# A change to a kernel

A Trainium2 kernel in raw Bass. Each change is traced through the code before it is run; then its result is given, and at the end why.

## The inputs

From the reference program:

~~~python
kernel_name = 'mk_xattn_ffn_d4_seqx_r8_385ab8'
~~~

The reference program's inputs, by name, type and shape:

~~~text
x: float32 [4, 512, 128]
ctx_1024: float32 [4, 32, 128]
mask_BxSxS2_ik1: int32 [4, 512, 32]
mask_BxS2_bk0: bool [4, 32]
L0_xattn_Wq: float32 [128, 128]
L0_xattn_bq: float32 [128]
L0_xattn_Wk: float32 [128, 128]
L0_xattn_bk: float32 [128]
L0_xattn_Wv: float32 [128, 128]
L0_xattn_bv: float32 [128]
L0_xattn_Wo: float32 [128, 128]
L0_xattn_bo: float32 [128]
L0_ffn_w_router: float32 [8, 128]
L0_ffn_w_gate: float32 [256, 128]
L0_ffn_w_down: float32 [8, 128, 256]
L1_xattn_Wq: float32 [128, 128]
L1_xattn_bq: float32 [128]
L1_xattn_Wk: float32 [128, 128]
L1_xattn_bk: float32 [128]
L1_xattn_Wv: float32 [128, 128]
L1_xattn_bv: float32 [128]
L1_ffn_Wg: float32 [128, 8]
L1_ffn_Ws1: float32 [128, 256]
L1_ffn_Ws3: float32 [128, 256]
L1_ffn_Ws2: float32 [256, 128]
L1_ffn_We1: float32 [8, 128, 256]
L1_ffn_We3: float32 [8, 128, 256]
L1_ffn_We2: float32 [8, 256, 128]
L2_xattn_q_w: float32 [128, 128]
L2_xattn_q_b: float32 [128]
L2_xattn_kv_w: float32 [128, 256]
L2_xattn_kv_b: float32 [256]
L2_xattn_proj_w: float32 [128, 128]
L2_xattn_proj_b: float32 [128]
L2_ffn_ln1_g: float32 [128]
L2_ffn_ln1_b: float32 [128]
L2_ffn_w1: float32 [512, 128]
L2_ffn_b1: float32 [512]
L2_ffn_ln2_g: float32 [512]
L2_ffn_ln2_b: float32 [512]
L2_ffn_w2: float32 [128, 512]
L2_ffn_b2: float32 [128]
L3_xattn_w_q: float32 [128, 128]
L3_xattn_b_q: float32 [128]
L3_xattn_w_k: float32 [128, 128]
L3_xattn_b_k: float32 [128]
L3_xattn_w_v: float32 [128, 128]
L3_xattn_b_v: float32 [128]
L3_xattn_w_o: float32 [128, 128]
L3_xattn_b_o: float32 [128]
L3_ffn_Wg: float32 [128, 12]
L3_ffn_Wup: float32 [12, 128, 512]
L3_ffn_bup: float32 [12, 512]
L3_ffn_Wdown: float32 [12, 512, 128]
L3_ffn_bdown: float32 [12, 128]
~~~

## The kernel

This version passes the check below. Parts that the changes do not touch are left out, as marked.

~~~python
import concourse.bass as bass
import numpy as np
from concourse import mybir
from contextlib import ExitStack
F32 = mybir.dt.float32
F16 = mybir.dt.float16
BF16 = mybir.dt.bfloat16
I32 = mybir.dt.int32
U32 = mybir.dt.uint32
U8 = mybir.dt.uint8
ALU = mybir.AluOpType
ACT = mybir.ActivationFunctionType
AX = mybir.AxisListType.X
P = 128
BATCHES, SEQ, KEYS = 4, 512, 32
TILES = SEQ // P
NTILES = BATCHES * TILES
HEADS, DEPTH = 16, 8
QUADS = 4
VCOLS = 36
E0, E1, E3 = 8, 8, 12
# ... lines 22 to 27 stand in the diff
MAGIC = float(0x5F3759DF)
W_GATE = 0
W_DOWN0 = W_GATE + 256
W_1 = W_DOWN0 + 2 * E0 * P
W_3 = W_1 + S1 * 256
W_2 = W_3 + S1 * 256
W_UP = W_2 + S1 * 256
W_DOWN3 = W_UP + E3 * 512
W_COLS = W_DOWN3 + E3 * 512
PIECE = 384
PIECES = W_COLS // PIECE
PIECES_L0 = -(-W_1 // PIECE)
PIECES_L1 = -(-W_UP // PIECE)
Q, K, V, O = 0, 1, 2, 3
ATT_AT = {0: 0, 1: 4, 2: 7, 3: 11}
C_BQ = {0: 0, 1: 2, 2: 4, 3: 6}
C_BK = {0: 1, 1: 3, 2: 5, 3: 7}
C_G1, C_B1, C_G2, C_B2, C_BUP = 8, 9, 10, 14, 18
C_COLS = C_BUP + 4 * E3
R_BV = {0: 0, 1: 128, 2: 256, 3: 384}
R_COLS = 512
B_O = {0: 0, 2: 128, 3: 256}
B_2, B_1 = 384, 512
B_COLS = 1024
K_ID, K_TRI, K_HEAD, K_QUAD, K_IOTA = 0, 128, 256, 272, 276
K_COLS = K_IOTA + 12
STAGES = 8
LN_COUNT = 16
class Chain:
    def __init__(self, eng, sem, per, rnd):
        self.eng, self.sem, self.per, self.rnd, self.at = eng, sem, per, rnd, 0
    def then(self, ins, between=None):
        self.at += 1
        ins.then_inc(self.sem, 1)
        if between:
            between()
        self.eng.wait_ge(self.sem, self.rnd * self.per + self.at)
    def done(self):
        assert self.at == self.per, (self.at, self.per)
def bcast(ap, axis, count):
    shape = list(ap.shape)
    shape.insert(axis, count)
    return ap.unsqueeze(axis).to_broadcast(shape)
def build(nc, x, ctx, attw, cols, rows, biases, router, moe_w, mlp_w, bdown, mask1, mask2, consts, out):
    stack = ExitStack()
    with stack:
        def sb(name, shape, dt=F32):
            return stack.enter_context(nc.sbuf_tensor(name, shape, dt))
        def sem(name):
            return stack.enter_context(nc.semaphore(name))
        def sems(prefix, *names):
            return {n: sem(f"{prefix}_{n}") for n in names}
        X = sb("X", [P, NTILES, P])
        ctxT = sb("ctxT", [P, BATCHES, QUADS, KEYS])
        aw = sb("aw", [P, 15, P])
        col = sb("col", [P, C_COLS])
        row = sb("row", [P, R_COLS])
        bias16 = sb("bias16", [1, 2, B_COLS], F16)
        wr = sb("wr", [P, E0 + E1 + E3])
        raw = [sb(f"raw{i}", [P, PIECE]) for i in range(2)]
        scaled = [sb(f"scaled{i}", [P, PIECE]) for i in range(2)]
        scale64 = sb("scale64", [P, 1])
        WH = sb("WH", [P, W_COLS], F16)
        WL = sb("WL", [P, W_COLS], F16)
        mw = sb("mw", [P, 2, 512])
        bd = sb("bd", [E3, P])
# ... lines 94 to 101 left out
        ones16 = sb("ones16", [P, P], F16)
        ones = sb("ones", [P, P])
        onesb = sb("onesb", [1, P], BF16)
        m2b = sb("m2b", [1, BATCHES, HEADS, KEYS], BF16)
        kT = sb("kT", [P, 4, BATCHES, KEYS])
        kbd02 = sb("kbd02", [P, BATCHES, HEADS, KEYS])
        kbd = {0: kbd02, 2: kbd02, 3: sb("kbd3", [P, BATCHES, HEADS, KEYS])}
        vbd = {l: sb(f"vbd{l}", [P, BATCHES, QUADS, VCOLS]) for l in (0, 2, 3)}
        v1 = sb("v1", [KEYS, BATCHES, P])
        xn = sb("xn", [P, TILES, P])
        xnT = sb("xnT", [P, SEQ])
        xh = sb("xh", [P, BATCHES, SEQ], F16)
        xl = sb("xl", [P, BATCHES, SEQ], F16)
        qT = sb("qT", [P, SEQ])
        big = sb("big", [P, 2, 4, SEQ])
        sub = [big[:, 0, j, :].rearrange("p (h k) -> p h k", k=KEYS) for j in range(2)]
        prob = [big[:, 0, 2 + j, :] for j in range(2)]
        probT = [big[:, 1, j, :].rearrange("p (c t) -> p c t", t=P) for j in range(2)]
        hh = sb("hh", [P, 2, 4, SEQ], F16)
        hl = sb("hl", [P, 2, 4, SEQ], F16)
        mx = sb("mx", [P, 2, HEADS])
        rinv = sb("rinv", [P, QUADS, 4])
        o = sb("o", [P, TILES, P])
        vrep = o
        oT = sb("oT", [P, SEQ])
        cwT = oT[0:E3, :]
        p1T = oT[0:KEYS, :]
        norm_x, norm_h = ({"stats": sb(f"stats_{i}", [P, TILES, 6]), "mean": sb(f"mean_{i}", [P, TILES]),
                           "var": sb(f"var_{i}", [P, TILES]), "rstd": sb(f"rstd_{i}", [P, TILES]),
                           "tmp": sb(f"tmp_{i}", [P, TILES])} for i in "xh")
        gate = sb("gate", [P, TILES, 12])
        logit3 = sb("logit3", [P, TILES, 12])
        gexp = sb("gexp", [P, TILES, 12])
        gtmp = sb("gtmp", [P, TILES, 12])
        pick = sb("pick", [P, TILES, 12])
        top = sb("top", [P, TILES, 8])
        topi = sb("topi", [P, TILES, 8], U32)
        gsum = sb("gsum", [P, TILES])
        gden = sb("gden", [P, TILES])
        gmax = sb("gmax", [P, TILES])
        mask16 = sb("mask16", [P, TILES, E0], F16)
        before = sb("before", [P, TILES + 1, E0], F16)
        cw = sb("cw", [P, TILES, 12])
        acc = o
        bias32 = big[0:1, 1, 2:4, :].rearrange("p a b -> p (a b)")
        inv1 = mx[:, 0, 0:TILES]
        allow, penal, s1a, s1b = (big[:, 1, 2, i * P:(i + 1) * P].rearrange("p (t k) -> p t k", k=KEYS)
                                  for i in range(4))
        qsum = sb("qsum", [P, 2])
        qs = sb("qs", [P, 4, 2])
        wq = mw
        pb = [stack.enter_context(nc.psum_tensor(f"pb{i}", [P, 512], F32)) for i in range(8)]
        hl_f = [hl[:, j, 0:2, :].bitcast(F32).rearrange("p a b -> p (a b)").rearrange("p (c t) -> p c t", t=P)
                for j in range(2)]
        ld = sems("ld", "first", "x0", "rows", "x", "att", "small", "const", "mlp", "m1", "m2", "bd", "stored")
        ld_w = [sem(f"ld_w{i}") for i in range(2)]
        w = sems("w", "raw_used")
        pre = sems("pre", "bias", "kT_mm", "kT", "v_mm", "v", "const", "kbd", "vbd", "dve", "abs", "abs_mm", "quant")
        shared = ("ln", "xn", "xT_mm", "xT", "q_mm", "q", "scores", "subbed", "exped", "pT_mm", "pT", "av",
                  "dve", "x")
        many = ("dve2", "normed", "oT_mm", "oT", "proj")
        heads_sems = sems("heads", *shared, *many)
        A = {0: heads_sems, 1: sems("single", *shared), 2: heads_sems, 3: heads_sems}
# ... lines 165 to 171 stand in the diff
        XADD = {"a0": (A[0]["x"], 1, 0), "f0": (F[0]["x"], 1, 0), "a1": (A[1]["x"], 1, 0), "f1": (F[1]["x"], 1, 0),
                "a2": (A[2]["x"], 1, ROUND0[2]), "f2": (M["x"], 1, 0), "a3": (A[3]["x"], 1, ROUND0[3]),
                "f3": (F[3]["x"], 1, 0)}
        SET = {"a0": (A[0], 0), "f0": (F[0], 0), "a1": (A[1], 0), "f1": (F[1], 0), "a2": (A[2], ROUND0[2]),
               "f2": (M, 0), "a3": (A[3], ROUND0[3]), "f3": (F[3], 0)}
        NEXT = {"a0": "f0", "f0": "a1", "a1": "f1", "f1": "a2", "a2": "f2", "f2": "a3", "a3": "f3", "f3": None}
        def following(stage, b, more):
            return (stage, b + 1) if more else (NEXT[stage], 0)
        ORDER = ["a0", "f0", "a1", "f1", "a2", "f2", "a3", "f3"]
        def stage_wait(eng, stage, b):
            n = ORDER.index(stage)
            if n == 0:
                eng.wait_ge(ld["x"], 16)
            else:
                s, k, done = XADD[ORDER[n - 1]]
                eng.wait_ge(s, (b + 1) * k + done)
        def last_stage_wait(eng, b):
            s, k, done = XADD[ORDER[STAGES - 1]]
            eng.wait_ge(s, (b + 1) * k + done)
        def place(e):
            return (0, AT_LAST) if e == S1 - 1 else (e % 2, 0)
        @block.sync
        def _(sp):
            xt = x.rearrange("(t p) d -> p t d", p=P)
            sp.dma_start(ctxT[:, :, :, :], ctx).then_inc(ld["first"], 16)
            sp.dma_start(aw[:, 0:4, :], attw[:, 0:4, :]).then_inc(ld["first"], 16)
            sp.dma_start(X[:, 0:TILES, :], xt[:, 0:TILES, :]).then_inc(ld["x0"], 16)
            sp.dma_start(col[:, :], cols).then_inc(ld["first"], 16)
            sp.dma_start(kc[:, :], consts).then_inc(ld["const"], 16)
            sp.dma_start(row[:, :], rows.to_broadcast([P, R_COLS])).then_inc(ld["rows"], 16)
            sp.dma_start(aw[:, 4:15, :], attw[:, 4:15, :]).then_inc(ld["att"], 16)
            sp.dma_start(bias32, biases).then_inc(ld["rows"], 16)
            sp.dma_start(X[:, TILES:NTILES, :], xt[:, TILES:NTILES, :]).then_inc(ld["x"], 16)
            sp.dma_start(wr[:, :], router).then_inc(ld["small"], 16)
            for n in range(PIECES):
                if n >= 2:
                    sp.wait_ge(w["raw_used"], n - 1)
                if n == PIECES_L0:
                    sp.dma_start(mw[:, :, :], mlp_w).then_inc(ld["mlp"], 16)
                    sp.dma_start(m1[:, :, :], mask1.rearrange("(t p) k -> p t k", p=P)).then_inc(ld["m1"], 16)
                    sp.dma_start(m2[:, :, :], mask2).then_inc(ld["m2"], 16)
                    sp.dma_start(bd[:, :], bdown).then_inc(ld["bd"], 16)
                sp.dma_start(raw[n % 2][:, :], moe_w[:, n * PIECE:(n + 1) * PIECE]).then_inc(ld_w[n % 2], 16)
            for b in range(BATCHES):
                last_stage_wait(sp, b)
                sp.dma_start(out[b * SEQ:(b + 1) * SEQ, :].rearrange("(t p) d -> p t d", p=P),
                             X[:, b * TILES:(b + 1) * TILES, :]).then_inc(ld["stored"], 16)
            sp.wait_ge(ld["stored"], 16 * BATCHES)
        @block.gpsimd
        def _(pool):
            nc.gpsimd.memset(ones[:, :], 1.0).then_inc(pre["const"], 1)
            nc.gpsimd.memset(ones16[:, :], 1.0).then_inc(pre["const"], 1)
            nc.gpsimd.memset(onesb[:, :], 1.0).then_inc(pre["const"], 1)
            pool.wait_ge(ld["const"], 16)
            nc.gpsimd.tensor_copy(tri16[:, :], kc[:, K_TRI:K_TRI + P]).then_inc(pre["const"], 1)
            nc.gpsimd.memset(before[:, 0, :], 0.0).then_inc(pre["const"], 1)
            nc.gpsimd.memset(scale64[:, :], WSCALE).then_inc(pre["const"], 1)
            pool.wait_ge(pre["const"], 6)
            def keys_apart(l):
                pool.wait_ge(pre["kT"], l + 1)
                for b in range(BATCHES):
                    ins = nc.gpsimd.tensor_tensor(kbd[l][:, b, :, :], bcast(kT[:, l, b, :], 1, HEADS),
# ... lines 234 to 252 left out
            with pool.Fori(0, BATCHES) as b:
                for e in range(S1):
                    j, at = place(e)
                    pool.wait_ge(s["hh"], 2 * (S1 * b + e) + 2)
                    nc.gpsimd.tensor_tensor(hl[:, j, at:at + 2, :], big[:, j, at:at + 2, :], hh[:, j, at:at + 2, :],
                                            ALU.subtract).then_inc(s["split"], 1)
        @block.scalar
        def _(act):
            A_ = nc.scalar.activation
            act.wait_ge(ld["first"], 48)
            def key_copy(l):
                act.wait_ge(pre["kT_mm"], l + 1)
                A_(kT[:, l, :, :], pb[l % 2][:, 0:P].rearrange("p (b k) -> p b k", k=KEYS), ACT.Identity,
                   bias=col[:, C_BK[l]:C_BK[l] + 1]).then_inc(pre["kT"], 1)
# ... lines 267 to 274 left out
            def query(stage, b):
                if stage is not None and stage[0] == "a":
# ... lines 277 to 279 left out
                    A_(qT[:, :], pb[6][:, :], ACT.Identity, bias=col[:, C_BQ[l]:C_BQ[l] + 1]).then_inc(s["q"], 1)
# ... lines 281 to 334 left out
                    if not left:
                        route_exp(1, 0)
                with act.Fori(0, BATCHES - 2) as b:
                    body(b, 2)
                body(BATCHES - 2, 1)
                body(BATCHES - 1, 0)
            def route_exp(l, b):
                s = F[l]
                if l == 1:
                    act.wait_ge(s["route_mm"], b + 1)
                    A_(gexp[:, :, 0:E1], pb[6][:, 0:TILES * E1].rearrange("p (t e) -> p t e", e=E1), ACT.Exp,
                       scale=-1.0).then_inc(s["gexp"], 1)
                else:
                    n = E0 if l == 0 else E3
                    act.wait_ge(s["diff"], b + 1)
                    A_(gexp[:, :, 0:n], gate[:, :, 0:n], ACT.Exp).then_inc(s["gexp"], 1)
            def moe0():
                s = F[0]
                def hidden(b, first=False):
                    for c in range(2):
                        act.wait_ge(s["up"], 2 * b + c + 1)
                        A_(big[:, 0, c, :], pb[c][:, :], ACT.Silu, scale=1.0 / WSCALE).then_inc(s["act"], 1)
                    act.wait_ge(s["act"], 2 * b + 2)
                    if not first:
                        act.wait_ge(s["down"], TILES * b)
                    A_(hh[:, 0, 0:2, :], big[:, 0, 0:2, :], ACT.Copy).then_inc(s["hh"], 1)
                def body(b, more):
                    turned(*following("f0", b, more))
                    query(*following("f0", b, more))
                    if more:
                        route_exp(0, b + 1)
                        hidden(b + 1)
                hidden(0, first=True)
                with act.Fori(0, BATCHES - 1) as b:
                    body(b, True)
                body(BATCHES - 1, False)
            def moe1():
                s = F[1]
                def hidden(b, e, j, at=0):
                    g = S1 * b + e
                    for c in range(2):
                        act.wait_ge(s["up"], 4 * g + 2 * c + 1)
                        A_(big[:, j, at + c, :], pb[c][:, :], ACT.Silu, scale=1.0 / WSCALE).then_inc(s["act"], 1)
                    for c in range(2):
                        act.wait_ge(s["prod"], 2 * g + c + 1)
                        A_(hh[:, j, at + c, :], big[:, j, at + c, :], ACT.Copy).then_inc(s["hh"], 1)
                def pair(b, p, at=0):
                    hidden(b, 2 * p + 1, 1)
                    hidden(b, 2 * p + 2, 0, at)
                def body(b, more):
                    with act.Fori(0, 2) as p:
                        pair(b, p)
                    turned(*following("f1", b, more))
                    pair(b, 2)
                    query(*following("f1", b, more))
                    if more:
                        route_exp(1, b + 1)
                    pair(b, 3, AT_LAST)
                    if more:
                        hidden(b + 1, 0, 0)
                hidden(0, 0, 0)
                with act.Fori(0, BATCHES - 1) as b:
                    body(b, True)
# ... lines 398 to 410 stand in the diff
                def copy_cwT(b):
                    act.wait_ge(s["cwT_mm"], b + 1)
                    A_(cwT[:, :], pb[7][0:E3, :], ACT.Copy).then_inc(s["cwT"], 1)
                def pair(b, p):
                    hidden(b, 2 * p + 1, 1)
                    hidden(b, 2 * p + 2, 0)
                def body(b, more):
                    with act.Fori(0, 2) as p:
                        pair(b, p)
                    if more:
                        turned("f3", b + 1)
                    with act.Fori(2, 4) as p:
# ... lines 423 to 435 stand in the diff
            def mlp():
                s = M
                def prep(b):
                    act.wait_ge(s["xT_mm"], b + 1)
                    A_(xnT[:, :], pb[6][:, :], ACT.Identity, scale=col[:, C_G1:C_G1 + 1],
                       bias=col[:, C_B1:C_B1 + 1]).then_inc(s["xT"], 1)
                def gelu(b, t, first=False):
                    act.wait_ge(s["up"], TILES * b + t + 1)
                    if not first:
                        act.wait_ge(s["n"], TILES * (b - 1) + t + 1)
                    A_(big[:, 1, t, :], pb[t][:, :], ACT.Gelu).then_inc(s["gelu"], 1)
                def affine(b, t):
                    act.wait_ge(s["nT_mm"], TILES * b + t + 1)
                    if t >= 2:
                        act.wait_ge(s["down"], TILES * b + t - 1)
                    for c in range(4):
                        ins = A_(hl_f[t % 2][:, c, :], pb[4 + t % 2][:, c * P:(c + 1) * P], ACT.Identity,
                                 scale=col[:, C_G2 + c:C_G2 + c + 1], bias=col[:, C_B2 + c:C_B2 + c + 1])
                    ins.then_inc(s["nT"], 1)
                def body(b, left):
                    if left == 0:
                        query("a3", 0)
                    if left:
                        for t in range(TILES):
                            gelu(b + 1, t)
                    for t in range(TILES):
                        affine(b, t)
                    if left > 1:
                        prep(b + 2)
                    elif left:
                        turned("a3", 0)
                prep(0)
                for t in range(TILES):
                    gelu(0, t, first=True)
                prep(1)
                with act.Fori(0, BATCHES - 2) as b:
                    body(b, 2)
                body(BATCHES - 2, 1)
                body(BATCHES - 1, 0)
            for n, stage in enumerate((lambda: heads(0), moe0, single, moe1, lambda: heads(2), mlp,
                                       lambda: heads(3), moe3)):
                if n < STAGES:
                    stage()
        @block.tensor
        def _(pe):
            mm = nc.tensor.matmul
            def pairs(dst, stat, mov, start, stop):
                (sh, sl), (mh, ml) = stat, mov
                mm(dst, sh, mh, start=start, stop=False)
                mm(dst, sl, mh, start=False, stop=False)
                return mm(dst, sh, ml, start=False, stop=stop)
            pe.wait_ge(ld["first"], 48)
            def keys(l):
                if l == 1:
                    pe.wait_ge(ld["att"], 16)
                if l >= 2:
                    pe.wait_ge(pre["kT"], l - 1)
                mm(pb[l % 2][:, 0:P], aw[:, ATT_AT[l] + K, :], ctxT[:, :, 0, :], start=True, stop=True)\
                    .then_inc(pre["kT_mm"], 1)
            def vals(l):
                if l >= 2:
                    pe.wait_ge(pre["v"], l - 1)
                for b in range(BATCHES):
# ... lines 499 to 516 left out
            def first_product(stage, b):
# ... lines 518 to 525 left out
                n, at = ((E0, 0), (E1, E0), None, (E3, E0 + E1))[l]
# ... lines 527 to 533 left out
            def heads(l):
# ... lines 535 to 616 left out
                if l == 0:
                    pe.wait_ge(pre["vbd"], 1)
                    pe.wait_ge(pre["bias"], 2)
# ... lines 620 to 646 left out
            def moe0():
# ... lines 648 to 650 left out
                def count(b):
                    pe.wait_ge(s["masks"], b + 1)
# ... lines 653 to 656 left out
                    ins.then_inc(s["count_mm"], 1)
                def up(b):
                    pe.wait_ge(s["xl"], b + 1)
                    for c in range(2):
                        pairs(pb[c][:, :], gate_w[c], (xh[:, b, :], xl[:, b, :]), True, True).then_inc(s["up"], 1)
                def down(b, t):
# ... lines 663 to 668 left out
                    for n in range(2):
                        for c in range(2):
                            at = W_DOWN0 + c * E0 * P + n * 512
                            tok = slice(t * P, (t + 1) * P)
                            ins = pairs(pb[2 + 2 * (t % 2) + n][:, :], (hh[:, 0, c, tok], hl[:, 0, c, tok]),
                                        (WH[:, at:at + 512], WL[:, at:at + 512]), c == 0, c == 1)
                    ins.then_inc(s["down"], 1)
                def body(b, more):
# ... lines 677 to 680 left out
                    if more:
                        up(b + 1)
# ... lines 683 to 687 left out
                up(0)
# ... lines 689 to 698 left out
            def moe1():
                s = F[1]
                def up(b, e, guard=True):
                    g = S1 * b + e
                    for c in range(2):
                        for i, base in enumerate((W_1, W_3)):
                            if guard and i:
                                pe.wait_ge(s["prod"], 2 * g + c - 1)
                            elif guard:
                                pe.wait_ge(s["act"], 2 * g + c - 1)
                            pairs(pb[2 * i + c][:, :], wpair(base + e * 256 + c * P),
                                  (xh[:, b, :], xl[:, b, :]), True, True).then_inc(s["up"], 1)
                def down(b, e, j, at=0, bank=None):
                    bank = 4 + j if bank is None else bank
                    pe.wait_ge(s["split"], S1 * b + e + 1)
                    for t in range(TILES):
                        tok = slice(t * P, (t + 1) * P)
                        for c in range(2):
                            ins = pairs(pb[bank][:, tok], (hh[:, j, at + c, tok], hl[:, j, at + c, tok]),
                                        wpair(W_2 + e * 256 + c * P), c == 0, c == 1)
                    ins.then_inc(s["down"], 1)
                def pair(b, p):
                    up(b, 2 * p + 1)
                    down(b, 2 * p, 0)
                    up(b, 2 * p + 2)
                    down(b, 2 * p + 1, 1)
                def body(b, more):
                    with pe.Fori(0, 2) as p:
                        pair(b, p)
                    up(b, 5)
                    turn_normal(*following("f1", b, more))
                    down(b, 4, 0)
                    up(b, 6)
                    down(b, 5, 1)
                    if not more:
                        abs_totals()
                    first_product(*following("f1", b, more))
                    pair(b, 3)
                    if more:
                        pe.wait_ge(s["xl"], b + 2)
                        up(b + 1, 0)
                    down(b, S1 - 1, 0, AT_LAST, BANK_LAST)
                pe.wait_ge(w["raw_used"], PIECES_L1)
                pe.wait_ge(s["xl"], 1)
                up(0, 0, guard=False)
                with pe.Fori(0, BATCHES - 1) as b:
                    body(b, True)
                body(BATCHES - 1, False)
            def moe3():
                s = F[3]
                def up(b, e, guard=True):
                    g = E3 * b + e
                    for c in range(4):
                        if guard:
                            pe.wait_ge(s["act"], 4 * g - 3 + c)
                        pairs(pb[c][:, :], wpair(W_UP + e * 512 + c * P),
                              (xh[:, b, :], xl[:, b, :]), True, True).then_inc(s["up"], 1)
                def down(b, e, j):
                    pe.wait_ge(s["split"], E3 * b + e + 1)
                    for t in range(TILES):
                        tok = slice(t * P, (t + 1) * P)
                        for c in range(4):
                            ins = pairs(pb[4 + j][:, tok], (hh[:, j, c, tok], hl[:, j, c, tok]),
                                        wpair(W_DOWN3 + e * 512 + c * P), c == 0, c == 3)
                    ins.then_inc(s["down"], 1)
                def turn_weights(b):
                    pe.wait_ge(s["cw"], b + 1)
                    for t in range(TILES):
                        ins = nc.tensor.transpose(pb[7][0:E3, t * P:(t + 1) * P], gate[:, t, :], ident)
                    ins.then_inc(s["cwT_mm"], 1)
                def bias(b):
                    pe.wait_ge(s["cwT"], b + 1)
                    for t in range(TILES):
                        ins = mm(pb[6][:, t * P:(t + 1) * P], cwT[:, t * P:(t + 1) * P], bd[:, :],
                                 start=True, stop=True)
                    ins.then_inc(s["bias_mm"], 1)
                def pair(b, p):
                    up(b, 2 * p + 1)
                    down(b, 2 * p, 0)
                    up(b, 2 * p + 2)
                    down(b, 2 * p + 1, 1)
                def body(b, more):
                    with pe.Fori(0, 2) as p:
                        pair(b, p)
                    if more:
                        turn_normal("f3", b + 1)
                    pair(b, 2)
                    if more:
                        first_product("f3", b + 1)
                    with pe.Fori(3, 5) as p:
                        pair(b, p)
                    up(b, E3 - 1)
                    if more:
                        turn_weights(b + 1)
                    down(b, E3 - 2, 0)
                    if more:
                        bias(b + 1)
                        up(b + 1, 0)
# ... lines 797 to 806 stand in the diff
                body(BATCHES - 1, False)
            def mlp():
                s = M
                def up(b, t):
                    if t == 0:
                        pe.wait_ge(s["xT"], b + 1)
                    for i in range(2):
                        mm(pb[t][:, :], ones16[0:1, :], bias16[0:1, i, B_1:B_1 + 512], start=i == 0, stop=False)
                    mm(pb[t][:, :], xnT[:, t * P:(t + 1) * P], wq[:, 0, :], start=False, stop=True)\
                        .then_inc(s["up"], 1)
                def turn(b, t):
                    pe.wait_ge(s["n"], TILES * b + t + 1)
                    if t >= 2:
                        pe.wait_ge(s["nT"], TILES * b + t - 1)
                    for c in range(4):
                        ins = nc.tensor.transpose(pb[4 + t % 2][:, c * P:(c + 1) * P],
                                                  big[:, 0, t, c * P:(c + 1) * P], ident)
                    ins.then_inc(s["nT_mm"], 1)
                def down(b, t):
                    dst = pb[7][:, t * P:(t + 1) * P]
                    for i in range(2):
                        mm(dst, ones16[0:1, :], bias16[0:1, i, B_2:B_2 + P], start=i == 0, stop=False)
                    pe.wait_ge(s["nT"], TILES * b + t + 1)
                    for c in range(4):
                        ins = mm(dst, hl_f[t % 2][:, c, :], wq[:, 1, c * P:(c + 1) * P],
                                 start=False, stop=c == 3)
                    ins.then_inc(s["down"], 1)
                def body(b, left):
                    if left == 0:
                        first_product("a3", 0)
                    if left:
                        for t in range(TILES):
                            up(b + 1, t)
                    for t in range(TILES):
                        turn(b, t)
                        if t:
                            down(b, t - 1)
                    down(b, TILES - 1)
                    if left > 1:
                        transposes(6, xn, s["xn2"], s["xT_mm"], b + 2)
                    elif left:
                        turn_normal("a3", 0)
                pe.wait_ge(pre["quant"], 2)
                transposes(6, xn, s["xn2"], s["xT_mm"], 0)
                for t in range(TILES):
                    up(0, t)
                transposes(6, xn, s["xn2"], s["xT_mm"], 1)
                with pe.Fori(0, BATCHES - 2) as b:
                    body(b, 2)
                body(BATCHES - 2, 1)
                body(BATCHES - 1, 0)
            for n, stage in enumerate((lambda: heads(0), moe0, single, moe1, lambda: heads(2), mlp,
                                       lambda: heads(3), moe3)):
                if n < STAGES:
                    stage()
        @block.vector
        def _(dve):
            ts_ = nc.vector.tensor_scalar
            tt = nc.vector.tensor_tensor
            stt = nc.vector.scalar_tensor_tensor
            def context_values(l):
                dve.wait_ge(pre["v_mm"], l + 1)
                src = pb[2 + l % 2]
# ... lines 870 to 885 left out
            def bias_pair():
                nc.vector.tensor_copy(bias16[:, 0, :], bias32).then_inc(pre["bias"], 1)
                dve.wait_ge(pre["bias"], 1)
                tt(bias16[:, 1, :], bias32, bias16[:, 0, :], ALU.subtract).then_inc(pre["bias"], 1)
# ... lines 890 to 1060 left out
            def low_part(l, b):
# ... lines 1062 to 1064 left out
                tt(xl[:, b, :], xnT[:, :], xh[:, b, :], ALU.subtract).then_inc(s["xl"], 1)
# ... lines 1066 to 1097 left out
            def route0(b, k):
# ... lines 1099 to 1114 left out
                elif k < 13:
                    t = k - 9
                    dve.wait_ge(F[0]["dve"], STEPS0 * b + k - 1)
                    tt(before[:, t + 1, :], before[:, t, :], mask16[:, t, :], ALU.add)\
                        .then_inc(F[0]["masks" if k == 12 else "dve"], 1)
                elif k == 13:
                    dve.wait_ge(F[0]["count_mm"], b + 1)
# ... lines 1122 to 1165 left out
            def route3(b, k):
                if k == 0:
                    dve.wait_ge(F[3]["route_mm"], b + 1)
                    nc.vector.tensor_copy(logit3[:, :, :], pb[6][:, 0:TILES * E3]
                                          .rearrange("p (t e) -> p t e", e=E3)).then_inc(F[3]["dve"], 1)
                elif k < 8:
                    if k > 2:
                        dve.wait_ge(F[3]["dve"], STEPS3 * b + k)
                    choose(k - 1, logit3, E3).then_inc(F[3]["dve"], 1)
                elif k == 8:
                    tt(gate[:, :, :], logit3[:, :, :], bcast(top[:, :, 0], 2, E3), ALU.subtract)\
                        .then_inc(F[3]["diff"], 1)
                else:
# ... lines 1179 to 1189 left out
                    else:
                        ins = tt(gate[:, :, :], gtmp[:, :, :], bcast(gden[:, :], 2, E3), ALU.mult)
                    ins.then_inc(F[3]["dve" if k < 13 else "cw"], 1)
            OTHER = {3: "abs", 11: "quant", 16: "quant", 17: "quant", 18: "quant"}
            def small_step(k):
# ... lines 1195 to 1202 left out
                t0, t1 = big[:, 1, 2, :], big[:, 1, 3, :]
                i = int(12 <= k < 17)
                sc, inv = qs[:, 1, i:i + 1], qs[:, 2, i:i + 1]
                if k < 2:
                    ins = stt(big[:, 1, 2 + k, :], mw[:, k, :], -1.0, mw[:, k, :], ALU.mult, ALU.max)
                elif k == 2:
                    ins = nc.vector.reduce_sum(qsum[:, :], big[:, 1, 2:4, :], AX)
# ... lines 1210 to 1233 left out
            def moe0():
                s = F[0]
                def split(b):
                    dve.wait_ge(s["hh"], b + 1)
                    tt(hl[:, 0, 0:2, :], big[:, 0, 0:2, :], hh[:, 0, 0:2, :], ALU.subtract).then_inc(s["split"], 1)
# ... lines 1239 to 1286 left out
                body(BATCHES - 2, 1)
                body(BATCHES - 1, 0)
            def moe1():
                s = F[1]
                def begin(b, first=False):
                    dve.wait_ge(s["cw"], b + 1)
                    nc.vector.tensor_copy(cw[:, :, 0:E1], gate[:, :, 0:E1])
                    if not first:
                        dve.wait_ge(s["x"], b)
                    nc.vector.memset(acc[:, :, :], 0.0).then_inc(s["diff"], 1)
                    dve.wait_ge(s["diff"], b + 1)
                def multiply(b, e):
                    j, at = place(e)
                    for c in range(2):
                        dve.wait_ge(s["act"], 2 * (S1 * b + e) + c + 1)
                        dve.wait_ge(s["up"], 4 * (S1 * b + e) + 2 * c + 2)
                        stt(big[:, j, at + c, :], pb[2 + c][:, :], 1.0 / WSCALE, big[:, j, at + c, :],
                            ALU.mult, ALU.mult).then_inc(s["prod"], 1)
                def body(b, more):
                    def aside(slot):
                        if slot < 17:
                            prep(*following("f1", b, more), slot)
                        elif more and slot == 20:
                            low_part(1, b + 1)
                        elif more and 30 <= slot < 42:
                            route1(b + 1, slot - 30)
                        elif not more and slot < 21:
                            small_step(slot - 17)
                        elif not more and 26 <= slot < 41:
                            small_step(slot - 22)
                        if not more and 28 <= slot < 45:
                            if slot == 43:
                                norm_free("a2", 0)
                            prep("a2", 1, slot - 28)
                    def weights(e):
                        if e < E1:
                            return lambda t: cw[:, t, e:e + 1]
                        return lambda t: 1.0 / (3.0 * WSCALE)
                    for e in range(S1):
                        last = e == S1 - 1
                        if not last:
                            multiply(b, e + 1)
                        elif more:
                            multiply(b + 1, 0)
                        add_expert(s, b, e, S1, BANK_LAST if last else 4 + e % 2, weights(e), aside, 5 * e)
                        aside(5 * e + 4)
                    add_batch(s, b, S1)
                    if more:
                        begin(b + 1)
                begin(0, first=True)
                multiply(0, 0)
                with dve.Fori(0, BATCHES - 1) as b:
                    body(b, True)
                body(BATCHES - 1, False)
            def moe3():
                s = F[3]
                def begin(b, first=False):
                    nc.vector.tensor_copy(cw[:, :, 0:E3], gate[:, :, :])
                    if not first:
                        dve.wait_ge(s["x"], b)
                    dve.wait_ge(s["bias_mm"], b + 1)
                    nc.vector.tensor_copy(acc[:, :, :], pb[6][:, :].rearrange("p (t d) -> p t d", d=P))\
                        .then_inc(s["bias"], 1)
# ... lines 1350 to 1356 stand in the diff
                def body(b, more):
                    def aside(slot):
                        if not more:
                            return
                        if slot < 17:
                            prep("f3", b + 1, slot)
                        elif slot == 30:
                            low_part(3, b + 1)
                        elif 36 <= slot < 45:
                            route3(b + 1, slot - 36)
                        elif 48 <= slot < 53:
                            route3(b + 1, slot - 39)
                    for e in range(E3):
                        after = (b, e + 1) if e < E3 - 1 else (b + 1, 0)
                        for half in range(2):
                            if e < E3 - 1 or more:
                                split(*after, (e + 1) % 2, half)
                            aside(6 * e + half)
                        add_expert(s, b, e, E3, 4 + e % 2, lambda t: cw[:, t, e:e + 1], aside, 6 * e + 2)
                    add_batch(s, b, E3)
                    if more:
                        begin(b + 1)
                for half in range(2):
                    split(0, 0, 0, half)
                dve.wait_ge(s["cw"], 1)
                begin(0, first=True)
                with dve.Fori(0, BATCHES - 1) as b:
                    body(b, True)
                body(BATCHES - 1, False)
            def prep2(b, step):
                if step < 17:
                    prep("f2", b, step)
                else:
                    if step == 17:
                        dve.wait_ge(M["xn"], b + 1)
                    ln_step(step - 17, LN_COUNT * b, M["ln2"], lambda t: xn[:, t, :], lambda t: xn[:, t, :], M["xn2"])
            def mlp():
                s = M
                def hidden_step(b, k):
                    if k < 2:
                        dve.wait_ge(s["gelu"], TILES * b + 2 * k + 2)
                    ln_step(k, 15 * b, s["dve"], lambda t: big[:, 1, t, :], None, None, 512, norm_h)
                def hidden_norm(b, t):
                    if t == 0:
                        dve.wait_ge(s["dve"], 15 * (b + 1))
                    ts_(big[:, 0, t, :], big[:, 1, t, :], norm_h["mean"][:, t:t + 1], norm_h["rstd"][:, t:t + 1],
                        ALU.subtract, ALU.mult).then_inc(s["n"], 1)
                def add(b):
                    dve.wait_ge(s["down"], TILES * b + TILES)
                    xs = X[:, bass.ds(TILES * b, TILES), :]
                    tt(xs, pb[7][:, :].rearrange("p (t d) -> p t d", d=P), xs, ALU.add).then_inc(s["x"], 1)
                def statistics(b, ahead, steps):
                    for step in range(4, 15):
                        ahead(step)
                    for k in range(15):
                        hidden_step(b, k)
                        for step in (2 * k + 15, 2 * k + 16):
                            if step < steps:
                                ahead(step)
                def body(b, left):
                    def ahead(step):
                        if left > 1:
# ... lines 1419 to 1445 left out
def layout(i):
# ... lines 1447 to 1457 left out
    cols = [i["L0_xattn_bq"][:, None], i["L0_xattn_bk"][:, None], i["L1_xattn_bq"][:, None],
# ... lines 1459 to 1462 left out
            i["L3_ffn_bup"].reshape(4 * E3, P).T]
# ... lines 1464 to 1473 left out
    down3 = i["L3_ffn_Wdown"].reshape(E3, 4, P, P).transpose(2, 0, 1, 3).reshape(P, -1)
# ... lines 1475 to 1509 left out
~~~

## The check

Each version is built for the chip and then run in the instruction-level simulator with its race detector on. The run must end, and the outputs must be finite and agree with the reference within bounds. A version can fail by a data race, a semaphore race, a deadlock, NaN or inf, wrong values, a read of memory that it has not written, or a refusal by the build. The simulator fills memory that was never written with NaN and refuses most reads of bytes that still belong to an earlier tile.

## Change 1, to the kernel above

~~~diff
--- before.py
+++ after.py
@@ -22,6 +22,7 @@
 S1 = E1 + 1
 AT_LAST = 2
 BANK_LAST = 7
+BY_DVE = 9
 CAPACITY = -(-BATCHES * SEQ * 5 // (E0 * 4))
 WSCALE = 64.0
 EPS = 1e-5
@@ -165,7 +166,7 @@
         ROUND0 = {0: 0, 1: 0, 2: BATCHES, 3: 2 * BATCHES}
         common = ("ln", "xn", "xT_mm", "xT", "xh", "xl", "route_mm", "diff", "gexp", "dve", "cw", "up", "act", "hh",
                   "split", "down", "acc", "x")
-        own = {0: ("masks", "count_mm"), 1: ("prod",), 3: ("cwT_mm", "cwT", "bias_mm", "bias")}
+        own = {0: ("masks", "count_mm"), 1: ("prod",), 3: ("high", "cwT_mm", "cwT", "bias_mm", "bias")}
         F = {l: sems(f"f{l}", *common, *own[l]) for l in (0, 1, 3)}
         M = sems("m", "ln", "xn", "ln2", "xn2", "xT_mm", "xT", "up", "gelu", "dve", "n", "nT_mm", "nT", "down", "x")
         block = stack.enter_context(nc.Block())
@@ -398,13 +399,13 @@
                 body(BATCHES - 1, False)
             def moe3():
                 s = F[3]
-                def hidden(b, e, j):
+                def hidden(b, e, j, high=True):
                     g = E3 * b + e
                     for c in range(4):
                         act.wait_ge(s["up"], 4 * g + c + 1)
                         A_(big[:, j, c, :], pb[c][:, :], ACT.Gelu, scale=1.0 / WSCALE,
                            bias=col[:, bass.ds(C_BUP + 4 * e + c, 1)]).then_inc(s["act"], 1)
-                        if c >= 2:
+                        if high and c >= 2:
                             act.wait_ge(s["act"], 4 * g + 2 * c - 2)
                             A_(hh[:, j, 2 * c - 4:2 * c - 2, :], big[:, j, 2 * c - 4:2 * c - 2, :], ACT.Copy)\
                                 .then_inc(s["hh"], 1)
@@ -423,13 +424,14 @@
                         pair(b, p)
                     if more:
                         route_exp(3, b + 1)
-                    pair(b, 4)
+                    hidden(b, BY_DVE, 1, high=False)
+                    hidden(b, BY_DVE + 1, 0)
                     hidden(b, E3 - 1, 1)
                     if more:
                         copy_cwT(b + 1)
                         hidden(b + 1, 0, 0)
+                copy_cwT(0)
                 hidden(0, 0, 0)
-                copy_cwT(0)
                 with act.Fori(0, BATCHES - 1) as b:
                     body(b, True)
                 body(BATCHES - 1, False)
@@ -797,10 +799,9 @@
                     down(b, E3 - 1, 1)
                 pe.wait_ge(w["raw_used"], PIECES)
                 pe.wait_ge(pre["quant"], 3)
-                pe.wait_ge(s["xl"], 1)
-                up(0, 0, guard=False)
                 pe.wait_ge(A[3]["x"], BATCHES + ROUND0[3])
                 turn_weights(0)
+                up(0, 0, guard=False)
                 bias(0)
                 with pe.Fori(0, BATCHES - 1) as b:
                     body(b, True)
@@ -1350,7 +1351,12 @@
                     dve.wait_ge(s["bias"], b + 1)
                 def split(b, e, j, half):
                     at = slice(2 * half, 2 * half + 2)
-                    dve.wait_ge(s["hh"], 2 * (E3 * b + e) + half + 1)
+                    if e == BY_DVE and half == 0:
+                        dve.wait_ge(s["act"], 4 * (E3 * b + e) + 4)
+                        nc.vector.tensor_copy(hh[:, j, :, :], big[:, j, :, :]).then_inc(s["high"], 1)
+                        dve.wait_ge(s["high"], b + 1)
+                    elif e != BY_DVE:
+                        dve.wait_ge(s["hh"], 2 * ((E3 - 1) * b + e - (e > BY_DVE)) + half + 1)
                     ins = tt(hl[:, j, at, :], big[:, j, at, :], hh[:, j, at, :], ALU.subtract)
                     if half:
                         ins.then_inc(s["split"], 1)
~~~

### Trace

1. The diff, in order.
 - `BY_DVE = 9`: a new constant.
 - `own[3]` gains the semaphore `"high"`.
 - Scalar `hidden(..., high=True)`: with `high=False` the two `hh` copies and their two `s["hh"]` increments are skipped; the four `big` writes and `act` increments stay.
 - Scalar `body`: `pair(b, 4)` becomes experts 9 (no copies, slot 1) and 10 (slot 0). At the start `copy_cwT(0)` moves ahead of `hidden(0, 0, 0)` (`oT`, pb7, `big`, pb0-3).
 - Tensor start: `pe.wait_ge(s["xl"], 1)` is removed; `up(0, 0, guard=False)` moves behind the `A[3]["x"]` wait and `turn_weights(0)`.
 - Vector `split`: expert 9 waits on `act`, copies all of `hh[:, j]`, increments and waits on `high`; the `hh` count of the other experts changes.

2. Semaphore budget. The printed sets hold ld 12 + 2, w 1, pre 12, heads 19, single 14, F[0] 20, F[1] 19, F[3] 18 + 5 = 23, M 14, which is 136. The Trainium skill gives 256 per NeuronCore. 136 is under the 256 on the core, of which some are reserved, so this likely closes.

3. Are the `hh` counts right? The scalar engine now adds 2 for each of 11 experts, 22 per batch. The wait is `2 * ((E3 - 1) * b + e - (e > BY_DVE)) + half + 1`.
 - b=0, e=0: 1 and 2. e=8: 17 and 18. The scalar engine has reached 18 after expert 8.
 - e=10: 2*(10-1) = 18, so 19 and 20, exactly the two copies of expert 10.
 - e=11: 21 and 22.
 - `after = (b + 1, 0)` at b=0: 23 and 24, the first copies of batch 1. Batch 3, e=11: 2*(33+10) = 86, so 87 and 88, the final total 4*22.
 No wait is early or beyond the total. `e` is a Python number at each call, so the branch is static even with `b` a loop value; `e > BY_DVE` contributes 0 or 1.

4. Is the skipped expert the right one on both sides? The scalar loops cover p=0,1 (experts 1 to 4), p=2,3 (5 to 8), then 9 in slot 1, 10 in slot 0, 11 in slot 1. The vector loop calls `split(*after, (e + 1) % 2, half)`, so expert 9 is split at e=8 with j=1. Slots agree.

5. The vector copy of expert 9. It reads `big[:, 1]` after `dve.wait_ge(s["act"], 4 * (E3 * b + e) + 4)`. For b=0 this is 40; ten experts at four increments give 40, the last gelu of expert 9. For b=3 it is 4*45+4 = 184 of 192. Only the scalar engine increments `act`, and expert 9 still does so four times.
 The output is F16 in SBUF from F32 in SBUF, 128 partitions, shapes [P, 4, 512] on both sides; VectorE may write that. Starts are at partition 0, so the subtraction's two inputs share a quadrant.

6. Can the subtraction read stale `hh`? The Trainium skill's VectorE page warns that a Vector read after a Vector write is not safe without a semaphore. Here the copy does `.then_inc(s["high"], 1)` and `dve.wait_ge(s["high"], b + 1)` follows: 1 in batch 0, 4 in batch 3, one increment per batch. Half 1 has no wait of its own, but the copy covered all four columns blocks (`hh[:, j, :, :]`) and its wait stands earlier on the same queue. Closed by that wait.

7. Can the copy overwrite `hh[:, 1]` while expert 7's `down` reads it? On the tensor queue, pair p issues `up(2p+1)`, `down(2p)`, `up(2p+2)`, `down(2p+1)`. `down(7)` ends pair 3 and `up(9)` opens pair 4. The Trainium skill states that matmuls complete in program order, so the `up` increments of expert 9 imply `down(7)` has finished. The gelus of 9 wait for those, and the vector copy waits for the gelus. `hl[:, 1]` is covered by the same chain, and the scalar engine's last write of `hh[:, 1]` (expert 7) was awaited by `split(7)`, which precedes `down(7)`.

8. Who overwrites `hh[:, 1]` and `big[:, 1]` next? Expert 11 on the scalar engine, after `up(11)`, which is issued after `down(9)`. `down(9)` waits `split >= 12b + 10`, whose increment is on the second subtraction, behind both the copy and the `high` wait. So both the copy's write and the reads of `big[:, 1]` are finished. Likewise expert 10 writes `big[:, 0]` after `up(10)`, which follows `down(8)` and so `split(8)`.

9. Does the longer wait at half 0 close a cycle? At e=8 the vector engine waits for all gelus of expert 9 before `aside(48)`. The scalar engine, before expert 9, executes `route_exp(3, b + 1)`, which waits for `diff`. That is `route3` k=8, slot 44, inside e=7, ahead of the new wait. `up(9)` waits only for gelus of expert 8 through `act >= 4g-3+c`, and sits behind `down(7)`, whose split was issued at e=6. `first_product` for b+1 stands before pair 3, fed by earlier slots as before. Expert 9 thus completes without the vector engine. `down(9)` then waits for this split, and nothing before it needs `down(9)`. No cycle.

10. Banks 4 and 5: `down(9)` writes pb5, last read by `add_expert(7)`. `split(9)` stands behind that call on the vector queue, as it did before; VectorE is strict FIFO by the Trainium skill. The added copy moves nothing across it.

11. The new start. Tensor: `A[3]["x"]` wait, `turn_weights(0)` (waits `cw >= 1`, writes pb7), `up(0,0)`, `bias(0)` (waits `cwT`). Scalar: `copy_cwT(0)` waits `cwT_mm`, then `hidden(0,0,0)` waits `up`. Vector: `split(0,0,...)` waits `hh`, then `cw`, then `begin`. Does `cw` ever depend on this split? The vector code of `moe3` that issues `route3` does so only for b+1, so `cw` for batch 0 comes from the preceding stage, ahead of the split. The order cw, transpose, cwT copy, gelu, split, bias has no cycle.

12. The removed `xl` wait. `up(0,0)` reads `xh[:, 0]` and `xl[:, 0]`. What orders them now? `turn_weights` waits `cw >= 1`. `low_part` increments `xl` on the vector queue and the last `route3` step increments `cw` on that queue too. For later batches the printed aside places `low_part(3, b + 1)` at slot 30 and `route3` at 36 to 52, and `up(b + 1, 0)` has no `xl` wait; the `cw` wait of `turn_weights(b + 1)` stands before it. For batch 0 the placing of `low_part` in the attention stage is left out; it must be before `moe3`, since `moe3` only calls it for b+1. The `A[3]["x"]` wait for the final batch is a second late fence ahead of `up(0,0)`. Nothing printed shows an `xl` write behind both, though the exact lines are not visible.

13. Other memory at the start. `up(0,0)` writes pb0-3 later than before, behind the whole attention stage, so `big[:, 0]`, which aliases `sub` and `prob`, gets its first gelu later too. `copy_cwT(0)` writes `oT` after the transposes, which stand behind the `A[3]["x"]` wait; former `oT` readers on the tensor queue precede it. `bias(0)` still waits for `cwT`.

14. Values. Expert 9's high part is the F16 rounding of the same `big`, and the low part is the difference from it, so even a rounding difference between engines would be absorbed by `hl`.

15. Weighing: the counts, slot reuse and wait order hold in the printed code. The riskiest new access is `up(0,0)` reading `xl[:, 0]` without its own wait; `turn_weights`' `pe.wait_ge(s["cw"], b + 1)` together with the `A[3]["x"]` wait covers it as far as visible. The forecast is a pass, with the left-out batch 0 placing as the remaining doubt.

Verdict before the run: it passes the check (chance of passing: 87 in 100).

### Result

The version passed the check.

## Why change 1 passed

A near version failed with a semaphore race:

~~~text
SemaphoreRace: DVE (I-9543) waits for semaphore $212 f3_hh >= 19, which can be met by DVE (I-9537) (incremented it to 20) and also by Activation (I-1460) (incremented it to 21): on hardware the wait may pass after either.
~~~

From that version to this one:

~~~diff
--- before.py
+++ after.py
@@ -167,5 +167,5 @@
         common = ("ln", "xn", "xT_mm", "xT", "xh", "xl", "route_mm", "diff", "gexp", "dve", "cw", "up", "act", "hh",
                   "split", "down", "acc", "x")
-        own = {0: ("masks", "count_mm"), 1: ("prod",), 3: ("cwT_mm", "cwT", "bias_mm", "bias")}
+        own = {0: ("masks", "count_mm"), 1: ("prod",), 3: ("high", "cwT_mm", "cwT", "bias_mm", "bias")}
         F = {l: sems(f"f{l}", *common, *own[l]) for l in (0, 1, 3)}
         M = sems("m", "ln", "xn", "ln2", "xn2", "xT_mm", "xT", "up", "gelu", "dve", "n", "nT_mm", "nT", "down", "x")
@@ -1354,6 +1354,8 @@
                     if e == BY_DVE and half == 0:
                         dve.wait_ge(s["act"], 4 * (E3 * b + e) + 4)
-                        nc.vector.tensor_copy(hh[:, j, :, :], big[:, j, :, :]).then_inc(s["hh"], 2)
-                    dve.wait_ge(s["hh"], 2 * (E3 * b + e) + half + 1)
+                        nc.vector.tensor_copy(hh[:, j, :, :], big[:, j, :, :]).then_inc(s["high"], 1)
+                        dve.wait_ge(s["high"], b + 1)
+                    elif e != BY_DVE:
+                        dve.wait_ge(s["hh"], 2 * ((E3 - 1) * b + e - (e > BY_DVE)) + half + 1)
                     ins = tt(hl[:, j, at, :], big[:, j, at, :], hh[:, j, at, :], ALU.subtract)
                     if half:
~~~

The place most easily broken is the handover of `hh` for expert 9, because the vector engine now makes the high part that the scalar engine makes for the other eleven experts. In the near version the vector copy did `.then_inc(s["hh"], 2)` on the semaphore that the scalar engine also increments. The scalar engine does not wait for that copy before expert 10's copies. In batch 0 the count is 18 after expert 8, so the wait for 19 could be met by the vector copy reaching 20 or by a scalar copy. The message names that: `f3_hh >= 19`, met by DVE at 20 and also by Activation at 21.

Here the copy does `.then_inc(s["high"], 1)` and `dve.wait_ge(s["high"], b + 1)` follows, so `high` has one incrementing engine and one increment per batch. `hh` is left to the scalar engine alone, 22 per batch, and `2 * ((E3 - 1) * b + e - (e > BY_DVE)) + half + 1` counts that: 19 and 20 for expert 10, 88 at the end of batch 3. The rule, one wait met by increments of two unordered engines, comes from the message. The wait on `high` also meets the Trainium skill's demand for a semaphore between a Vector write and the next Vector read.

On a chip. No chip run of this version is shown, and a pass in the simulator leaves that open.

The trace in hindsight. The forecast was right. Steps 3 and 6 decided it: `hh` is counted for the scalar engine alone and `high` for the vector engine alone. Recounted, 22 per batch, 19 and 20 for expert 10, 23 for the first copy of batch 1, 87 and 88 at the end, and `act` 40 and 184 all hold, as does the semaphore total of 136. Steps 11 and 12 rested partly on left-out lines: where `cw` and `low_part` for batch 0 are issued in the attention stage. The pass settles for the simulator that `up(0, 0, guard=False)` without its own `xl` wait is ordered; the printed lines alone do not show it.

To carry over. When one item of a loop moves to another engine, and the old engine's later increments are ordered neither after the new engine's increment nor after the wait that counts it, give its completion a semaphore that only that engine increments, then recount every wait on the old semaphore with the item left out, in the first and last batch.
